# A change to a kernel

A Trainium2 kernel in Tile. Each change is traced through the code before it is run; then its result is given, and at the end why.

## The inputs

From the reference program:

~~~python
kernel_name = 'mk_prb_d1_jaxref_r8_3e673c'
~~~

The reference program's inputs, by name, type and shape:

~~~text
L0_attn_x: float32 [8, 512, 128]
L0_attn_ln_g: float32 [128]
L0_attn_ln_b: float32 [128]
L0_attn_combine_w: float32 [128, 256]
L0_attn_combine_b: float32 [128]
L0_attn_f_in_w: float32 [512, 128]
L0_attn_f_conv_w: float32 [256, 4]
L0_attn_f_conv_b: float32 [256]
L0_attn_f_x_w: float32 [40, 256]
L0_attn_f_dt_w: float32 [256, 8]
L0_attn_f_dt_b: float32 [256]
L0_attn_f_A_log: float32 [256, 16]
L0_attn_f_D: float32 [256]
L0_attn_f_out_w: float32 [128, 256]
L0_attn_b_in_w: float32 [512, 128]
L0_attn_b_conv_w: float32 [256, 4]
L0_attn_b_conv_b: float32 [256]
L0_attn_b_x_w: float32 [40, 256]
L0_attn_b_dt_w: float32 [256, 8]
L0_attn_b_dt_b: float32 [256]
L0_attn_b_A_log: float32 [256, 16]
L0_attn_b_D: float32 [256]
L0_attn_b_out_w: float32 [128, 256]
L0_ffn_router_w: float32 [8, 128]
L0_ffn_gate_w: float32 [8, 352, 128]
L0_ffn_up_w: float32 [8, 352, 128]
L0_ffn_down_w: float32 [8, 128, 352]
~~~

## The kernel

This version passes the check below. Parts that the changes do not touch are left out, as marked.

~~~python
from collections import defaultdict
from contextlib import ExitStack
from types import SimpleNamespace
import concourse.bass as bass
import concourse.tile as tile
from concourse import mybir
from concourse._compat import with_exitstack
from concourse.masks import make_identity
F32 = mybir.dt.float32
BF16 = mybir.dt.bfloat16
I32 = mybir.dt.int32
AF = mybir.ActivationFunctionType
ALU = mybir.AluOpType
AX = mybir.AxisListType
P = 128
EPS = 1e-5
DIRS = ("f", "b")
L, D, DI, R, NS, KC, E = 512, 128, 256, 8, 16, 4, 8
NH, NJ = DI // P, L // P
BY_ACT = (1, 3, 5, 7, 9, 11, 13, 15)
FIRST_BY_ACT = (3, 5, 7, 11, 13, 15)
LAST_BY_ACT, LAST_C = BY_ACT + (4, 6, 10, 12, 14), (11, 13, 15)
ROWS, ROW_C, ROW_DT = 3 * NS, 64, 96
NX = ROW_DT + R
def columns():
    at, n = {}, 0
# ... lines 27 to 38 left out
        at[k] = slice(n, n + w)
# ... lines 40 to 42 left out
def block_kernel(ctx: ExitStack, tc: tile.TileContext, a: dict, out: bass.AP):
    nc = tc.nc
    x = a["x"]
    NB = x.shape[0]
    NT = NB * NJ
    NC = a["expert_w"].shape[2] // (3 * P)
    NK = NT + E - 1
    PS = bass.MemoryType.PSUM
    def pool(name, bufs, **k):
        return ctx.enter_context(tc.tile_pool(name=name, bufs=bufs, **k))
    const, big, tmp = pool("const", 1), pool("big", 1), pool("tmp", 1)
    two, stp, rep, ffn = pool("two", 2), pool("stp", 4), pool("rep", 6), pool("ffn", 4)
    ps_y, ps_b = pool("ps_y", 1, space=PS), pool("ps_b", 4, space=PS)
    ps_mm = pool("ps_mm", 2, space=PS)
    dram = pool("dram", 1, space=bass.MemoryType.DRAM)
    def mm(shape, name):
        return ps_mm.tile(shape, F32, tag="mm", name=name)
    def term(shape, name):
        return ps_b.tile(shape, F32, tag="b", name=name)
    xt = big.tile([P, NT, D], F32, name="xt")
    at, width = columns()
    pk = const.tile([P, width], F32, name="pk")
    cuts = [0, at["f", "conv_w"].start, at["b", "in"].start, at["f", "out"].start, width]
    for b in range(NB):
        nc.sync.dma_start(
            xt[:, b * NJ : (b + 1) * NJ, :], x[b].rearrange("(j p) h -> p j h", p=P)
        )
    for lo, hi in zip(cuts, cuts[1:]):
        nc.scalar.dma_start(pk[:, lo:hi], a["pack"][:, lo:hi])
    def halves(k, n):
        return pk[:, at[k]].rearrange("p (h n) -> p h n", n=n)
    rout = pk[:, at["rout"]]
    comb = halves("comb", D)
    comb_b = pk[0:1, at["comb_b"]]
    w = {}
    for i, d in enumerate(DIRS):
        w[d, "in"] = pk[:, at[d, "in"]]
        w[d, "out"] = pk[:, at[d, "out"]]
        w[d, "dt"] = halves("dt", DI)[ROW_DT : NX + 1, i, :]
        for k, n in (("conv_w", KC), ("conv_b", 1), ("A_log", NS), ("D", 1), ("x", NX)):
            w[d, k] = halves((d, k), n)
    eps = const.tile([P, 1], F32, name="eps")
    nc.gpsimd.memset(eps, EPS)
    ident = const.tile([P, P], F32, name="ident")
    make_identity(nc, ident)
    exch = const.tile([P, P], F32, name="exch")
    nc.gpsimd.memset(exch, 0.0)
    nc.gpsimd.affine_select(
        out=exch, in_=exch, compare_op=ALU.not_equal, fill=1.0,
        base=-(P - 1), pattern=[[1, P]], channel_multiplier=1,
    )
    cdt = const.tile([P, L], F32, name="cdt")
    nc.gpsimd.memset(cdt[ROW_DT:], 1.0)
    before = const.tile([P, P], F32, name="before")
    nc.gpsimd.memset(before, 1.0)
    nc.gpsimd.affine_select(
        out=before, in_=before, compare_op=ALU.is_gt, fill=0.0,
        base=0, pattern=[[1, P]], channel_multiplier=-1,
    )
    ones = const.tile([P, P], F32, name="ones")
    nc.gpsimd.memset(ones, 1.0)
    ramp = const.tile([P, NK + 1], F32, name="ramp")
    nc.gpsimd.iota(
        ramp, pattern=[[1, NK + 1]], base=0, channel_multiplier=0,
        allow_small_or_imprecise_dtypes=True,
    )
    steps = const.tile([P, NT], F32, name="steps")
    nc.gpsimd.tensor_scalar_mul(steps, ramp[:, :NT], float(P))
    begins = const.tile([P, E], F32, name="begins")
    nc.gpsimd.memset(begins, 0.0)
    desc = const.tile([P, E], F32, name="desc")
    nc.gpsimd.iota(
        desc, pattern=[[-1, E]], base=E, channel_multiplier=0,
        allow_small_or_imprecise_dtypes=True,
    )
    sel = const.tile([ROWS, NS, P], BF16, name="sel")
    empty = const.tile([P, D + 1], F32, name="empty")
    nc.gpsimd.memset(empty, 0.0)
    nc.gpsimd.iota(
        empty[:, D:], pattern=[[0, 1]], base=NT * P, channel_multiplier=1,
        allow_small_or_imprecise_dtypes=True,
    )
    def weights(d):
        A = const.tile([P, NH, NS], F32, name=f"{d}_A")
        nc.scalar.activation(A, w[d, "A_log"], AF.Exp)
        nc.scalar.mul(A, A, -1.0)
        w[d, "A"] = A
        dd = const.tile([P, NH, P], F32, name=f"{d}_dd")
        for h in range(NH):
            nc.gpsimd.tensor_scalar_mul(dd[:, h, :], ident, w[d, "D"][:, h, :])
        w[d, "dd"] = dd
    def selector():
        nothing = const.tile([P, 1], F32, name="nothing")
        nc.vector.memset(nothing, 0.0)
        for k in range(3):
            nc.gpsimd.affine_select(
                out=sel,
                in_=sel if k else nothing[:ROWS].unsqueeze(2).to_broadcast([ROWS, NS, P]), compare_op=ALU.not_equal, fill=1.0,
                base=-k * NS, pattern=[[-1, NS], [0, P]], channel_multiplier=1,
            )
    def project_weights(d, di):
        mo = const.tile([P, NH, D], F32, name=f"{d}_mo")
        p = mm([P, NH, D], f"pm_{d}")
        for h in range(NH):
            nc.tensor.matmul(
                p[:, h, :], w[d, "out"][:, h * P : (h + 1) * P], comb[:, di, :],
                start=True, stop=True,
            )
        w[d, "mo"] = mo
        return lambda: nc.scalar.copy(mo, p)
    mv = const.tile([P, NT, 2], F32, name="mv")
    rs = const.tile([P, NT], F32, name="rs")
    rs2 = const.tile([P, NT], F32, name="rs2")
    var = const.tile([P, NT], F32, name="var")
    nw = const.tile([P, NT], F32, name="nw")
    xn = {}
    more = const.tile([P, NT], F32, name="more")
    less = const.tile([P, NT], F32, name="less")
    both = const.tile([P, NT], F32, name="both")
    off = const.tile([P, NT], F32, name="off")
    def stats(t):
        st = two.tile([P, 6], F32, tag="st", name=f"st_{t}", bufs=4)
        nc.vector.bn_stats(st, xt[:, t, :])
        nc.vector.bn_aggr(mv[:, t, :], st)
    def inverse_root(dst, src, bias):
        nc.scalar.activation(dst, src, AF.Ln, bias=bias)
        nc.scalar.activation(dst, dst, AF.Exp, scale=-0.5)
    def newton(eng, dst, src, tmp_):
        eng.tensor_mul(tmp_, dst, dst)
        eng.tensor_mul(tmp_, tmp_, src)
        eng.tensor_scalar(tmp_, tmp_, -0.5, 1.5, ALU.mult, ALU.add)
        eng.tensor_mul(dst, dst, tmp_)
    def roots(lo, hi):
        k = slice(lo, hi)
        eng = nc.gpsimd if lo else nc.vector
# ... lines 178 to 194 left out
    def first_norm(t):
        if t % 8 == 0:
            xn[t // 8] = ffn.tile([P, 8, D + 1], F32, tag="we", name=f"xn_{t}", bufs=5)
# ... lines 198 to 201 left out
        dst = xn[t // 8][:, t % 8, :D]
# ... lines 203 to 210 left out
    GROUP = 4
    M = {}
    def logits(b):
        if b == 0:
            room = ffn.tile([P, GROUP * NC * P], F32, tag="g", name="room", bufs=1)
# ... lines 216 to 225 left out
    def turned(b):
        M["xnT", b] = two.tile([P, L], F32, name=f"xnT_{b}", tag="xnT", bufs=1)
        nc.scalar.copy(M["xnT", b], M["pt", b])
    def logits_mm(b):
        p = M["pl", b] = mm([P, NJ, E], f"pl_{b}")
        for j in range(NJ):
            nc.tensor.matmul(
                p[:, j, :], M["xnT", b][:, j * P : (j + 1) * P], rout, start=True, stop=True
            )
    def logits_end(b):
        nc.scalar.copy(M["pl"][:, b * NJ : (b + 1) * NJ, :], M["pl", b])
    def arrange():
        pl = M["pl"]
        def largest(src):
            mx = mm([P, NT], "mx")
            nc.vector.tensor_reduce(mx, src, AX.X, ALU.max)
            return mx.unsqueeze(2).to_broadcast([P, NT, E])
# ... lines 243 to 267 left out
        count, tiles, ends = (small[:, i] for i in range(3))
# ... lines 269 to 283 left out
        whose = const.tile([P, NK + 1], F32, name="whose")
        nc.vector.tensor_reduce(whose, past, AX.X, ALU.add)
        M["whose"] = const.tile([P, NK + 1], I32, name="whose_i")
# ... lines 287 to 293 left out
        mx = const.tile([P, NT], F32, name="mx")
        nc.vector.tensor_reduce(mx, rank, AX.X, ALU.add)
        yield
        M["row"] = const.tile([P, NT], I32, name="row_i")
        nc.gpsimd.tensor_copy(M["row"], mx)
    sorted_in = dram.tile([NK * P, D + 1], F32, name="sorted_in")
    by_token = dram.tile([(NT + 1) * P, D], F32, name="by_token")
    def clear(k):
        n = min(GROUP, NK - k)
        nc.sync.dma_start(
            sorted_in[k * P : (k + n) * P, :].rearrange("(k p) h -> p k h", p=P),
            empty.unsqueeze(1).to_broadcast([P, n, D + 1]),
        )
    def scatter(t):
        i = nc.gpsimd.indirect_dma_start(
            sorted_in[:, :], bass.IndirectOffsetOnAxis(ap=M["row"][:, t : t + 1], axis=0),
            xn[t // 8][:, t % 8, :], None,
        )
        tc.add_to_no_dep_group("scatter", i.ins)
    T, G = {}, {}
    def expert_load(k):
        e = nc.sync.value_load(M["whose"][0:1, k : k + 1], min_val=0, max_val=E - 1)
        T[k] = ffn.tile([P, 3, NC, P], F32, tag="we", name=f"we_{k}", bufs=5)
        nc.sync.dma_start(
            T[k].rearrange("p g c i -> p (g c i)"),
            a["expert_w"][bass.ds(e, 1), :, :].rearrange("o p k -> p (o k)"),
        )
    def rows_of(ks, t):
        return t[ks[0] * P : (ks[-1] + 1) * P, :].rearrange("(k p) h -> p k h", p=P)
    def tokens_load(ks):
        t = G[ks[0], "x"] = ffn.tile(
            [P, GROUP, D + 1], F32, tag="xe", name=f"xe_{ks[0]}", bufs=1
        )
        nc.sync.dma_start(t[:, : len(ks), :], rows_of(ks, sorted_in))
    def expert_in(ks):
        p = G[ks[0], "p"] = mm([P, GROUP, P], f"pxe_{ks[0]}")
        for i in range(len(ks)):
            nc.tensor.transpose(p[:, i, :], G[ks[0], "x"][:, i, :D], ident)
    def expert_in_end(ks):
        t = ffn.tile([P, GROUP, P], F32, tag="xeT", name=f"xeT_{ks[0]}", bufs=1)
        nc.scalar.copy(t[:, : len(ks)], G[ks[0], "p"][:, : len(ks)])
        G[ks[0], "xT"] = t
        G[ks[0], "to"] = two.tile([P, GROUP], I32, tag="to", name=f"to_{ks[0]}")
        nc.gpsimd.tensor_copy(G[ks[0], "to"][:, : len(ks)], G[ks[0], "x"][:, : len(ks), D])
    def pieces(ks, b):
        return range(4 * b, min(4 * b + 4, len(ks) * NC))
    def expert_mm(ks, b, which):
        p = G[ks[0], which, b] = mm([P, 4, P], f"pg_{ks[0]}{which}{b}")
        for q in pieces(ks, b):
            i, c = divmod(q, NC)
            nc.tensor.matmul(
                p[:, q - 4 * b, :], T[ks[i]][:, which, c, :], G[ks[0], "xT"][:, i, :],
                start=True, stop=True,
            )
    def part_of_g(ks, b):
        q = pieces(ks, b)
        g = G[ks[0], "g"].rearrange("p k c i -> p (k c) i")
        return g[:, q[0] : q[-1] + 1], len(q)
    def expert_gate_end(ks, b):
        if b == 0:
            G[ks[0], "g"] = ffn.tile(
                [P, GROUP, NC, P], F32, tag="g", name=f"g_{ks[0]}", bufs=1
            )
        g, n = part_of_g(ks, b)
        nc.scalar.copy(g, G[ks[0], 0, b][:, :n])
    def expert_silu(ks):
        g = G[ks[0], "g"][:, : len(ks)]
        nc.scalar.activation(g, g, AF.Silu)
    def expert_up_end(ks, b):
        g, n = part_of_g(ks, b)
        nc.vector.tensor_mul(g, g, G[ks[0], 1, b][:, :n])
    def expert_down(ks, part):
        if part == 0:
            G[ks[0], "p"] = mm([P, GROUP, D], f"pde_{ks[0]}")
        p = G[ks[0], "p"]
        for i, k in list(enumerate(ks))[2 * part : 2 * part + 2]:
            for c in range(NC):
                nc.tensor.matmul(
                    p[:, i, :], G[ks[0], "g"][:, i, c, :], T[k][:, 2, c, :],
                    start=(c == 0), stop=(c == NC - 1),
                )
    def expert_down_end(ks):
        ye = ffn.tile([P, GROUP, D], F32, tag="ye", name=f"ye_{ks[0]}", bufs=1)
        nc.scalar.copy(ye[:, : len(ks)], G[ks[0], "p"][:, : len(ks)])
        G[ks[0], "y"] = ye
    def send(ks, i):
        d = nc.gpsimd.indirect_dma_start(
            by_token[:, :],
            bass.IndirectOffsetOnAxis(ap=G[ks[0], "to"][:, i : i + 1], axis=0),
            G[ks[0], "y"][:, i, :], None,
        )
        tc.add_to_no_dep_group("send", d.ins)
    def fetch(b):
        t = G["out", b] = ffn.tile(
            [P, NJ, D], F32, tag=("xe", "xeT", "ye")[b % 3], name=f"moe_{b}", bufs=1
        )
        nc.sync.dma_start(
            t, by_token[b * L : (b + 1) * L, :].rearrange("(j p) h -> p j h", p=P)
        )
    def fetch_end(b):
        xs = xt[:, b * NJ : (b + 1) * NJ, :]
        nc.gpsimd.tensor_add(xs, xs, G["out", b])
    units = [(b, d) for b in range(NB) for d in DIRS]
    S = {}
    C = [{} for _ in units]
    def prepare(v):
        b, d = units[v]
        eng = nc.gpsimd if v else nc.vector
        here = v in (1, 3, 4, 5)
        ends_log = v in (4, 5)
        bank = mm if v else term
        c = C[v]
        cw, cb = w[d, "conv_w"], w[d, "conv_b"]
        def norm():
            S[b] = tmp.tile([P, NJ, D], F32, tag="xm", name=f"xm_{b}")
            for j in range(NJ):
                t = b * NJ + j
                nc.scalar.activation(
                    S[b][:, j, :], xt[:, t, :], AF.Identity,
                    bias=off[:, t : t + 1], scale=both[:, t : t + 1],
                )
        def residual():
            for t in range(b * NJ, (b + 1) * NJ):
                nc.gpsimd.tensor_scalar(
                    xt[:, t, :], xt[:, t, :], more[:, t : t + 1], less[:, t : t + 1],
                    ALU.mult, ALU.add,
                )
        def turn():
            p = c["p"] = bank([P, L], f"ptm_{v}")
            for j in range(NJ):
                dst = p[:, j * P : (j + 1) * P]
                if d == "f":
                    nc.tensor.transpose(dst, S[b][:, j, :], ident)
                else:
                    nc.tensor.matmul(dst, S[b][:, NJ - 1 - j, :], exch, start=True, stop=True)
        def turn_end():
            c["xin"] = tmp.tile([P, L], F32, name=f"xin_{v}", tag="xin")
            nc.scalar.activation(
                c["xin"], c["p"], AF.Identity, bias=pk[:, at["ln_b"]], scale=pk[:, at["ln_g"]]
            )
        def inner(h):
            p = c["pi", h] = bank([P, L], f"pi_{v}{h}")
            nc.tensor.matmul(
                p, w[d, "in"][:, h * P : (h + 1) * P], c["xin"], start=True, stop=True
            )
        def inner_end(h):
            if h == 0:
                c["acc"] = tmp.tile([P, NH, L], F32, tag="q", name=f"acc_{v}")
            nc.scalar.activation(
                c["acc"][:, h, :], c["pi", h], AF.Identity,
                bias=cb[:, h, :], scale=cw[:, h, KC - 1 : KC],
            )
        def conv(hs=range(NH)):
            for k in range(1, KC):
                for h in hs:
                    nc.vector.scalar_tensor_tensor(
                        c["acc"][:, h, k:], c["pi", h][:, : L - k],
                        cw[:, h, KC - 1 - k : KC - k], c["acc"][:, h, k:], ALU.mult, ALU.add,
                    )
        def gates(k):
            p = c["pz", k] = bank([P, 2, DI], f"pz_{v}{k}")
            for j in range(2):
                t = (k * 2 + j) * P
                nc.tensor.matmul(
                    p[:, j, :], c["xin"][:, t : t + P], w[d, "in"][:, DI:],
                    start=True, stop=True,
                )
        def silu():
            c["z"] = two.tile([P, NJ, DI], F32, tag="z", name=f"z_{v}")
            c["u"] = two.tile([P, NH, L], F32, tag="u", name=f"u_{v}")
            for h in range(NH):
                nc.scalar.activation(c["u"][:, h, :], c["acc"][:, h, :], AF.Silu)
            for k in range(2):
                nc.scalar.activation(c["z"][:, 2 * k : 2 * k + 2, :], c["pz", k], AF.Silu)
        def after_silu():
            nc.scalar.preload_act_table_set("natural_log_exp_and_others")
        def proj():
            p = c["px"] = bank([P, L], f"px_{v}")
            for h in range(NH):
                nc.tensor.matmul(
                    p[:NX], w[d, "x"][:, h, :], c["u"][:, h, :],
                    start=(h == 0), stop=(h == NH - 1),
                )
        def tokens_b():
            p = c["pbt"] = bank([P, NJ, NS], f"pbt_{v}")
            for j in range(NJ):
                nc.tensor.transpose(
                    p[:, j, :], cdt[:NS, j * P : (j + 1) * P], ident[:NS, :NS]
                )
        def proj_end():
            nc.scalar.copy(cdt[:NX], c["px"][:NX])
            c["cd"] = dram.tile([NS, L], F32, tag="cd", name=f"cd_{v}", bufs=3)
            nc.sync.dma_start(c["cd"], cdt[ROW_C : ROW_C + NS])
            c["bc"] = two.tile([ROWS, L], BF16, tag="bc", name=f"bc_{v}")
            c["rest"] = tmp.tile([2 * NS, L], F32, tag="rest", name=f"rest_{v}")
            nc.scalar.copy(c["bc"], c["px"][:ROWS])
        def tokens_b_end():
            c["bt"] = two.tile([P, NJ, NS], F32, tag="bt", name=f"bt_{v}")
            nc.scalar.copy(c["bt"], c["pbt"])
        def split(k):
            m = (2 - k) * NS
            src = c["rest"] if k else cdt
            eng.tensor_sub(c["rest"][:m], src[:m], c["bc"][:m])
        def split_end(k):
            m = (2 - k) * NS
            nc.scalar.copy(c["bc"][:m], c["rest"][:m])
        def steps_of(h):
            p = c["pd", h] = bank([P, L], f"pd_{v}{h}")
            nc.tensor.matmul(
                p, w[d, "dt"][:, h * P : (h + 1) * P], cdt[ROW_DT : NX + 1],
                start=True, stop=True,
            )
        def size(h):
            if h == 0:
                c["q"] = tmp.tile([P, NH, L], F32, tag="q", name=f"q_{v}")
            nc.scalar.activation(c["q"][:, h, :], c["pd", h], AF.Abs)
        def powers(k=slice(0, NH)):
            if k.start == 0:
                c["ln"] = tmp.tile([P, NH, L], F32, tag="yt", name=f"ln_{v}")
            q = c["q"][:, k]
            nc.scalar.activation(q, q, AF.Exp, scale=-1.0)
            nc.scalar.activation(c["ln"][:, k], q, AF.Ln, bias=1.0)
        def lost(k=slice(0, NH)):
            if k.start == 0:
                c["w"] = tmp.tile([P, NH, L], F32, tag="w", name=f"w_{v}")
            if v == 0:
                nc.vector.tensor_scalar(
                    c["w"][:, k], c["q"][:, k], 1.0, 1.0, ALU.add, ALU.subtract
                )
            else:
                nc.vector.scalar_tensor_tensor(
                    c["w"], c["q"], 1.0,
                    c["one"].unsqueeze(2).to_broadcast([P, NH, L]), ALU.add, ALU.subtract,
                )
        def one():
            c["one"] = mm([P, 1], f"one_{v}")
            nc.tensor.matmul(c["one"], ones[0:1, :], ones[0:1, 0:1], start=True, stop=True)
        def log1p(k=slice(0, NH)):
            x, y = c["w"][:, k], c["ln"][:, k]
            eng.tensor_sub(x, c["q"][:, k], x)
            if not ends_log:
                eng.tensor_add(x, x, y)
        def delta(h):
            if h == 0:
                c["delta"] = two.tile([P, NH, L], F32, tag="delta", name=f"delta_{v}")
                c["du"] = two.tile([P, NH, L], F32, tag="du", name=f"du_{v}")
# ... lines 540 to 548 left out
        def times_u(h):
            if not here:
                eng.tensor_mul(c["du"][:, h, :], c["delta"][:, h, :], c["u"][:, h, :])
        def tokens_du(h):
            p = c["pdu", h] = mm([P, NJ, P], f"pdu_{v}{h}")
            for j in range(NJ):
                nc.tensor.transpose(
                    p[:, j, :], c["du"][:, h, j * P : (j + 1) * P], ident
                )
        def tokens_du_end(h):
            if h == 0:
                c["dut"] = two.tile([P, NJ, DI], F32, tag="dut", name=f"dut_{v}")
            nc.scalar.copy(c["dut"][:, :, h * P : (h + 1) * P], c["pdu", h])
        do = lambda f, *k: lambda: f(*k)
        if v == 0:
            return SimpleNamespace(**{
                k: f for k, f in locals().items() if callable(f)
            })
        first = [(-4 if v == 2 else -6, "ev2", norm), (0, "ev", residual)] if d == "f" else []
        return first + [
            (-1, "pe", turn), (0, "ev", turn_end),
            (0, "pe", do(inner, 0)), (0, "pe", do(inner, 1)),
            (1, "ev", do(inner_end, 0)), (1, "ev", do(inner_end, 1)),
            (2, "dv", conv),
            (2, "pe", do(gates, 0)), (2, "pe", do(gates, 1)),
            (3, "ev2", silu), (3, "ev2", after_silu),
            (4, "pe", proj), (5, "ev", proj_end),
            (5, "pe", tokens_b), (6, "ev", tokens_b_end),
            (6, "pe", do(steps_of, 0)), (6, "pe", do(steps_of, 1)),
            (7, "ev", do(size, 0)), (7, "ev", do(size, 1)),
            (6, "ev", do(split, 0)), (8, "ev2", do(split_end, 0)),
            (9, "ev2", do(split, 1)), (11, "ev2", do(split_end, 1)),
            (7, "ev", powers), (7, "pe0", one), (8, "dv", lost), (9, "ev", log1p),
            (10, "pe", do(steps_of, 0)), (11, "dv", do(delta, 0)),
            (11, "pe", do(steps_of, 1)), (12, "dv", do(delta, 1)),
            (12, "ev", do(times_u, 0)), (13, "ev", do(times_u, 1)),
            (12, "pe", do(tokens_du, 0)), (13, "ev", do(tokens_du_end, 0)),
            (13, "pe", do(tokens_du, 1)), (14, "ev", do(tokens_du_end, 1)),
        ]
    K = defaultdict(dict)
    NSTEP = len(units) * NS
    def part(s):
        u, n = divmod(s, NS)
        return units[u], n, C[u], K[s]
    def by_act(s):
        sets = {0: FIRST_BY_ACT, len(units) - 1: LAST_BY_ACT}
        return s % NS in sets.get(s // NS, BY_ACT)
    def c_in_psum(s):
        return s >= NSTEP - NS and s % NS in LAST_C
    def decay(s):
        if s >= NSTEP:
            return
        (b, d), n, c, k = part(s)
        k["dA"] = stp.tile([P, NH, L], F32, tag="dA", name=f"dA_{s}")
# ... lines 603 to 607 left out
        if c_in_psum(s):
            return
        k["cs"] = rep.tile([P, L], F32, tag="cs", name=f"cs_{s}")
        nc.sync.dma_start(k["cs"], c["cd"][n : n + 1, :].to_broadcast([P, L]))
    def scaled(s):
        if s >= NSTEP or not by_act(s):
            return
        _, n, c, k = part(s)
        k["dbt"] = two.tile([P, NJ, DI], F32, tag="dbt", name=f"dbt_{s}")
        for j in range(NJ):
            nc.scalar.activation(
                k["dbt"][:, j, :], c["dut"][:, j, :], AF.Copy,
                scale=c["bt"][:, j, n : n + 1],
            )
    def spread(s, h):
        if s >= NSTEP:
            return
        _, n, c, k = part(s)
        k["b", h] = ps_b.tile([P, L], F32, tag="b", name=f"b_{s}{h}")
        if by_act(s):
            for j in range(NJ):
                nc.tensor.transpose(
                    k["b", h][:, j * P : (j + 1) * P],
                    k["dbt"][:, j, h * P : (h + 1) * P], ident,
                )
        elif h == 0:
            nc.tensor.matmul(k["b", 0], sel[:, n, :], c["bc"], start=True, stop=True)
    def product(s, h):
        if s >= NSTEP or by_act(s):
            return
        _, n, c, k = part(s)
        nc.vector.tensor_mul(k["b", h], c["du"][:, h, :], k["b", 0])
    def scan(s, h):
        _, n, c, k = part(s)
        if h == 0:
            k["hs"] = stp.tile([P, NH, L], F32, tag="hs", name=f"hs_{s}", bufs=6)
        nc.vector.tensor_tensor_scan(
            k["hs"][:, h, :], k["dA"][:, h, :], k["b", h], 0.0, ALU.mult, ALU.add
        )
    def spread_c(s):
        if s >= NSTEP or not c_in_psum(s):
            return
        n, k = s % NS, K[s]
        k["cs"] = mm([P, L], f"c_{s}")
        row = slice(ROW_C, ROW_C + NS)
        nc.tensor.matmul(
            k["cs"], ident[row, ROW_C + n : ROW_C + n + 1].to_broadcast([NS, P]), cdt[row],
            start=True, stop=True,
        )
    def times_c(s):
        k = K[s]
        if c_in_psum(s):
            for h in range(NH):
                nc.vector.tensor_mul(k["hs"][:, h, :], k["hs"][:, h, :], k["cs"])
        else:
            nc.gpsimd.tensor_mul(
                k["hs"], k["hs"], k["cs"].unsqueeze(1).to_broadcast([P, NH, L])
            )
    def sum_up(s):
        if not 0 <= s < NSTEP:
            return
        (b, d), n, c, k = part(s)
        if n == 0:
            c["py"] = ps_y.tile([P, NJ, DI], F32, tag="y", name=f"py_{s}")
        def add_up(j, h, block, weight, **kw):
            nc.tensor.matmul(
                c["py"][:, j, h * P : (h + 1) * P],
                block[:, h, j * P : (j + 1) * P], weight, skip_group_check=True, **kw,
            )
        for h in range(NH):
            for j in range(NJ):
                add_up(
                    j, h, k["hs"], ident, is_transpose=True,
                    start=(n == 0 and j % (NJ // 2) == 0 and h == 0), stop=(n == NS - 1),
                )
        if 0 <= n - 5 < NJ * NH:
            j, h = divmod(n - 5, NH)
            add_up(j, h, c["u"], w[d, "dd"][:, h, :], start=False, stop=False)
        del K[s]
    def conclude(v):
        b, d = units[v]
        c = C[v]
        def gate(ks=range(0, NJ, 2)):
            if "yt" not in c:
                c["yt"] = tmp.tile([P, NJ, DI], F32, tag="yt", name=f"yt_{v}")
            for k in ks:
                nc.vector.tensor_mul(
                    c["yt"][:, k : k + 2], c["py"][:, k : k + 2], c["z"][:, k : k + 2]
                )
        def turned(dst, j, h):
            if d == "f":
                nc.tensor.transpose(dst, c["yt"][:, j, h * P : (h + 1) * P], ident)
            else:
                nc.tensor.matmul(
                    dst, c["yt"][:, NJ - 1 - j, h * P : (h + 1) * P], exch,
                    start=True, stop=True,
                )
        def block(y, h, j):
            return y[:, h, j, :] if len(y.shape) == 4 else y[:, h, j * P : (j + 1) * P]
        def back(h):
            p = c["pyb", h] = mm([P, L], f"pyb_{v}{h}")
            for j in range(NJ):
                turned(p[:, j * P : (j + 1) * P], j, h)
        def back_end(h):
            if h == 0:
                c["y"] = tmp.tile([P, NH, L], F32, tag="y", name=f"y_{v}")
            nc.scalar.copy(c["y"][:, h, :], c["pyb", h])
        def project(js=range(NJ), whole=True):
            if whole or js[0] == 0:
                c["po"] = mm([P, NJ, D], f"po_{v}_{js[0]}")
            p = c["po"]
            for j in js:
                for h in range(NH):
                    nc.tensor.matmul(
                        p[:, j, :], block(c["y"], h, j), w[d, "mo"][:, h, :],
                        start=(h == 0 and (d == "b" or j == js[0])),
                        stop=(d == "b" and h == NH - 1), skip_group_check=(d == "f"),
                    )
            if d == "f":
                nc.tensor.matmul(
                    p[:, js[0] : js[-1] + 1, :], ones[0:1, :],
                    comb_b.unsqueeze(1).to_broadcast([1, len(js), D]),
                    start=False, stop=True, skip_group_check=True,
                )
        def total(js=range(NJ)):
            xs = xt[:, b * NJ + js[0] : b * NJ + js[-1] + 1, :]
            nc.vector.tensor_add(xs, c["po"][:, js[0] : js[-1] + 1], xs)
        def by_pairs():
            y = tmp.tile([P, NJ, NH, P], F32, tag="y", name=f"y_{v}")
            c["y"] = y.rearrange("p j h t -> p h j t")
            pairs = [range(k, k + 2) for k in range(0, NJ, 2)]
            for i, js in enumerate(pairs):
                gate((NJ - 2 - js[0],) if d == "b" else (js[0],))
                p = c["pyb", i] = mm([P, 2, NH, P], f"pyb_{v}{i}")
                for j in js:
                    for h in range(NH):
                        turned(p[:, j - js[0], h, :], j, h)
                copy = nc.scalar.copy if i == 0 else nc.vector.tensor_copy
                copy(y[:, js[0] : js[-1] + 1], p)
            for js in pairs:
                project(js)
                total(js)
                nc.sync.dma_start(
                    out[b].rearrange("(j p) h -> p j h", p=P)[:, js[0] : js[-1] + 1, :],
                    xt[:, b * NJ + js[0] : b * NJ + js[-1] + 1, :],
                )
        if v == len(units) - 1:
            return [(2, "dv", by_pairs)]
        do = lambda f, *k: lambda: f(*k)
        return [
            (2, "dv", gate),
            (3, "pe2", do(back, 0)), (4, "ev", do(back_end, 0)),
            (4, "pe2", do(back, 1)), (5, "ev", do(back_end, 1)),
            (7, "pe", do(project, range(2), False)),
            (8, "pe", do(project, range(2, NJ), False)), (9, "dv", total),
        ]
    def store(b):
        nc.sync.dma_start(
            out[b].rearrange("(j p) h -> p j h", p=P), xt[:, b * NJ : (b + 1) * NJ, :]
        )
    plan = defaultdict(list)
    def add(step, kind, f):
        plan[step, kind].append(f)
    def run(step, kind):
        for f in plan.pop((step, kind), ()):
            f()
    first = prepare(0)
    for v in range(1, len(units)):
        for n, kind, f in prepare(v):
            add((v - 1) * NS + n, kind, f)
    for v in range(len(units)):
        for n, kind, f in conclude(v):
            add((v + 1) * NS + n, kind, f)
    XN = (0, 9, 11, 13, NS, NS + 4, NS + 7, NS + 9)
    for t in range(NJ, NT):
        add(XN[t // NJ], "ev2", lambda t=t: first_norm(t))
    for t in range(NJ):
        add(0, "ev2", lambda t=t: first_norm(t))
    add(1, "ev", first.residual)
    add(3, "ev2", lambda: weights("b"))
    for b in range(NB):
        m = (7, 10, 12, 14, NS + 2, NS + 8, NS + 9, NS + 11)[b]
        add(m, "pe2", lambda b=b: logits(b))
        add(m + 1, "ev2", lambda b=b: turned(b))
        m = (8, 11, 13, 15, NS + 5, NS + 9, NS + 10, NS + 12)[b]
# ... lines 793 to 805 left out
    for g, ks in enumerate(groups):
# ... lines 807 to 809 left out
        for b in range(-(-len(ks) * NC // 4)):
            m = o + (13, 14, 14)[b]
            add(m, "pe2", lambda ks=ks, b=b: expert_mm(ks, b, 0))
            add(m + 1, "ev", lambda ks=ks, b=b: expert_gate_end(ks, b))
            m = o + NS + (3, 8, 9)[b]
            add(m, "pe2" if b else "pe0", lambda ks=ks, b=b: expert_mm(ks, b, 1))
            add(m + 1, "dv", lambda ks=ks, b=b: expert_up_end(ks, b))
        add(o + 9, "ev", lambda ks=ks: tokens_load(ks))
        add(o + 12, "pe2", lambda ks=ks: expert_in(ks))
        add(o + 13, "ev", lambda ks=ks: expert_in_end(ks))
        add(o + NS + 3, "ev", lambda ks=ks: expert_silu(ks))
        for h in range(2):
            add(o + NS + 10 + h, "pe2", lambda ks=ks, h=h: expert_down(ks, h))
        add(o + NS + 12, "late", lambda ks=ks: expert_down_end(ks))
        for i in range(len(ks)):
            at_ = 2 * NS + 2 + i // 2 if g < len(groups) - 1 else NS + 13 + i
            add(o + at_, "ev2", lambda ks=ks, i=i: send(ks, i))
    o = (begin + len(groups)) * NS + NS + 1
    for b in range(NB):
        add(o + b, "ev", lambda b=b: fetch(b))
        add(o + 3 + b, "ev", lambda b=b: fetch_end(b))
        if b < NB - 1:
            add(max(o + 4 + b, (2 * b + 2) * NS + 10), "ev", lambda b=b: store(b))
    for k in range(0, NK, GROUP):
        add(3 + k // GROUP, "ev", lambda k=k: clear(k))
    for t in range(NJ):
        stats(t)
    nc.scalar.preload_act_table_set("natural_log_exp_and_others")
    for _ in roots(0, NJ):
        pass
    weights("f")
    selector()
    ends = [project_weights(d, di) for di, d in enumerate(DIRS)]
    first.norm()
    first.turn()
    first.turn_end()
    for end in ends:
        end()
    for t in range(NJ, 5 * NJ):
        stats(t)
    for h in range(NH):
        first.inner(h)
        first.inner_end(h)
        first.conv((h,))
    for h in range(NH):
        first.gates(h)
    for t in range(5 * NJ, NT):
        stats(t)
    rest_of = roots(NJ, NT)
    first.silu()
    first.after_silu()
    next(rest_of)
    first.proj()
    first.proj_end()
    first.tokens_b()
    next(rest_of)
    first.split(0)
    first.split_end(0)
    next(rest_of)
    AHEAD = 3
    for h in range(NH):
        k = slice(h, h + 1)
        first.steps_of(h)
        first.size(h)
        first.powers(k)
        if h == 0:
            first.split(1)
            first.split_end(1)
            first.tokens_b_end()
        first.lost(k)
        first.log1p(k)
        first.delta(h)
        first.times_u(h)
    for _ in rest_of:
        pass
# ... lines 885 to 889 left out
    for h in range(NH):
        first.tokens_du(h)
    decay(1)
    for h in range(NH):
        first.tokens_du_end(h)
    scaled(1)
    for h in range(NH):
# ... lines 897 to 900 left out
    for s in range(NSTEP + 3):
        run(s, "ev")
        run(s, "ev2")
        decay(s + AHEAD)
        scaled(s + 3)
        run(s, "late")
        if s < NSTEP:
            scan(s, 0)
# ... lines 909 to 925 left out
def kernel(**inputs):
# ... lines 927 to 929 left out
    pre, ff = "L0_attn_", "L0_ffn_"
    src = {"x": inputs[pre + "x"]}
    dtype = src["x"].dtype
    at, width = columns()
    pack = np.zeros((P, width), dtype)
    def put(key, v):
        pack[:, at[key]] = np.asarray(v).reshape(P, -1)
    def by_half(v):
        v = np.asarray(v)
        return v.reshape(NH, P, -1).transpose(1, 0, 2)
    put("ln_g", inputs[pre + "ln_g"])
    put("ln_b", inputs[pre + "ln_b"])
    put("rout", np.asarray(inputs[ff + "router_w"]).T)
    put("comb", np.asarray(inputs[pre + "combine_w"]).T.reshape(2, P, D).transpose(1, 0, 2))
    for i, d in enumerate(DIRS):
        v = {k: np.asarray(inputs[f"{pre}{d}_{k}"]) for k in (
            "in_w", "conv_w", "conv_b", "x_w", "dt_w", "dt_b", "A_log", "D", "out_w"
        )}
# ... lines 948 to 950 left out
        put((d, "out"), v["out_w"])
        xw = np.zeros((DI, NX), dtype)
        for k in range(3):
            xw[:, k * NS : (k + 1) * NS] = v["x_w"][R : R + NS].T
        xw[:, ROW_C : ROW_C + NS] = v["x_w"][R + NS :].T
        xw[:, ROW_DT:] = v["x_w"][:R].T
        put((d, "x"), by_half(xw))
        c = slice(at["dt"].start + i * DI, at["dt"].start + (i + 1) * DI)
        pack[ROW_DT:NX, c] = v["dt_w"].T
        pack[NX, c] = v["dt_b"]
    pack[0, at["comb_b"]] = inputs[pre + "combine_b"]
    src["pack"] = pack
    gate, up, down = (np.asarray(inputs[ff + k]) for k in ("gate_w", "up_w", "down_w"))
    n_e, I, H = gate.shape
    n = -(-I // P)
    ew = np.zeros((n_e, P, 3, n, P), gate.dtype)
    ew[:, :, 0].reshape(n_e, P, n * P)[..., :I] = gate.transpose(0, 2, 1)
    ew[:, :, 1].reshape(n_e, P, n * P)[..., :I] = up.transpose(0, 2, 1)
    for c in range(n):
        piece = down[:, :, c * P : (c + 1) * P].transpose(0, 2, 1)
        ew[:, : piece.shape[1], 2, c] = piece
    src["expert_w"] = ew.reshape(n_e, P, -1)
    nc = bacc.Bacc("TRN2", target_bir_lowering=False, num_devices=1)
    arrays, aps = {}, {}
    for name, v in src.items():
        arrays[f"in_{name}"] = v = np.ascontiguousarray(v)
        aps[name] = nc.dram_tensor(
            f"in_{name}", v.shape, mybir.dt.from_np(v.dtype), kind="ExternalInput"
        ).ap()
    out = nc.dram_tensor("out", src["x"].shape, F32, kind="ExternalOutput").ap()
    with tile.TileContext(nc, schedule_with_timeline_sim=True) as tc:
        with tc.manual_schedule():
            block_kernel(tc, aps, out)
    r = run_bass_kernel_spmd(nc, [arrays], core_ids=[0])
    return r.results[0]["out"]
~~~

## The check

Each version is built for the chip and then run in the instruction-level simulator with its race detector on. The run must end, and the outputs must be finite and agree with the reference within bounds. A version can fail by a data race, a semaphore race, a deadlock, NaN or inf, wrong values, a read of memory that it has not written, or a refusal by the build. The simulator fills memory that was never written with NaN and refuses most reads of bytes that still belong to an earlier tile. Tile gives a tile its slot at its first write; tiles of one tag take their slots in the order in which the code first writes them, while other ready work may be reordered; a deadlock over slots is found when the kernel is built.

## Change 1, to the kernel above

~~~diff
--- before.py
+++ after.py
@@ -73,7 +73,10 @@
         return pk[:, at[k]].rearrange("p (h n) -> p h n", n=n)
     rout = pk[:, at["rout"]]
     comb = halves("comb", D)
-    comb_b = pk[0:1, at["comb_b"]]
+    comb_b = pk[0:3, at["comb_b"]]
+    bias = comb_b.bitcast(BF16).rearrange("p (n two) -> p n two", two=2)[:, :, 1]
+    one_row = const.tile([3, P], BF16, name="one_row")
+    nc.gpsimd.memset(one_row, 1.0)
     w = {}
     for i, d in enumerate(DIRS):
         w[d, "in"] = pk[:, at[d, "in"]]
@@ -140,6 +143,9 @@
                 in_=sel if k else nothing[:ROWS].unsqueeze(2).to_broadcast([ROWS, NS, P]), compare_op=ALU.not_equal, fill=1.0,
                 base=-k * NS, pattern=[[-1, NS], [0, P]], channel_multiplier=1,
             )
+    def bias_pieces():
+        for m in (2, 1):
+            nc.gpsimd.tensor_sub(comb_b[:m], comb_b[:m], bias[:m])
     def project_weights(d, di):
         mo = const.tile([P, NH, D], F32, name=f"{d}_mo")
         p = mm([P, NH, D], f"pm_{d}")
@@ -450,21 +456,19 @@
                         c["acc"][:, h, k:], c["pi", h][:, : L - k],
                         cw[:, h, KC - 1 - k : KC - k], c["acc"][:, h, k:], ALU.mult, ALU.add,
                     )
-        def gates(k):
-            p = c["pz", k] = bank([P, 2, DI], f"pz_{v}{k}")
-            for j in range(2):
-                t = (k * 2 + j) * P
-                nc.tensor.matmul(
-                    p[:, j, :], c["xin"][:, t : t + P], w[d, "in"][:, DI:],
-                    start=True, stop=True,
-                )
+        def gates(h):
+            p = c["pz", h] = bank([P, L], f"pz_{v}{h}")
+            nc.tensor.matmul(
+                p, w[d, "in"][:, DI + h * P : DI + (h + 1) * P], c["xin"],
+                start=True, stop=True,
+            )
         def silu():
-            c["z"] = two.tile([P, NJ, DI], F32, tag="z", name=f"z_{v}")
+            c["z"] = two.tile([P, NH, L], F32, tag="z", name=f"z_{v}")
             c["u"] = two.tile([P, NH, L], F32, tag="u", name=f"u_{v}")
             for h in range(NH):
                 nc.scalar.activation(c["u"][:, h, :], c["acc"][:, h, :], AF.Silu)
-            for k in range(2):
-                nc.scalar.activation(c["z"][:, 2 * k : 2 * k + 2, :], c["pz", k], AF.Silu)
+            for h in range(NH):
+                nc.scalar.activation(c["z"][:, h, :], c["pz", h], AF.Silu)
         def after_silu():
             nc.scalar.preload_act_table_set("natural_log_exp_and_others")
         def proj():
@@ -687,63 +691,58 @@
     def conclude(v):
         b, d = units[v]
         c = C[v]
-        def gate(ks=range(0, NJ, 2)):
+        def leave(copy=nc.scalar.copy, js=range(NJ)):
             if "yt" not in c:
                 c["yt"] = tmp.tile([P, NJ, DI], F32, tag="yt", name=f"yt_{v}")
-            for k in ks:
-                nc.vector.tensor_mul(
-                    c["yt"][:, k : k + 2], c["py"][:, k : k + 2], c["z"][:, k : k + 2]
-                )
+            k = slice(js[0], js[-1] + 1)
+            copy(c["yt"][:, k], c["py"][:, k])
         def turned(dst, j, h):
-            if d == "f":
-                nc.tensor.transpose(dst, c["yt"][:, j, h * P : (h + 1) * P], ident)
-            else:
-                nc.tensor.matmul(
-                    dst, c["yt"][:, NJ - 1 - j, h * P : (h + 1) * P], exch,
-                    start=True, stop=True,
-                )
-        def block(y, h, j):
-            return y[:, h, j, :] if len(y.shape) == 4 else y[:, h, j * P : (j + 1) * P]
+            nc.tensor.transpose(dst, c["yt"][:, j, h * P : (h + 1) * P], ident)
         def back(h):
             p = c["pyb", h] = mm([P, L], f"pyb_{v}{h}")
             for j in range(NJ):
                 turned(p[:, j * P : (j + 1) * P], j, h)
-        def back_end(h):
+        def gate(h):
             if h == 0:
                 c["y"] = tmp.tile([P, NH, L], F32, tag="y", name=f"y_{v}")
-            nc.scalar.copy(c["y"][:, h, :], c["pyb", h])
+            y = c["y"][:, h, :] if d == "f" else c["y"][:, h, ::-1]
+            nc.vector.tensor_mul(y, c["pyb", h], c["z"][:, h, :])
         def project(js=range(NJ), whole=True):
-            if whole or js[0] == 0:
+            new = whole or js[0] == 0
+            if new:
                 c["po"] = mm([P, NJ, D], f"po_{v}_{js[0]}")
             p = c["po"]
+            if new and d == "f":
+                nc.tensor.matmul(
+                    p, one_row, bias.unsqueeze(1).to_broadcast([3, NJ, D]),
+                    start=True, stop=False, skip_group_check=True,
+                )
             for j in js:
                 for h in range(NH):
                     nc.tensor.matmul(
-                        p[:, j, :], block(c["y"], h, j), w[d, "mo"][:, h, :],
-                        start=(h == 0 and (d == "b" or j == js[0])),
-                        stop=(d == "b" and h == NH - 1), skip_group_check=(d == "f"),
+                        p[:, j, :], c["y"][:, h, j * P : (j + 1) * P], w[d, "mo"][:, h, :],
+                        start=(d == "b" and h == 0), stop=(h == NH - 1),
+                        skip_group_check=(d == "f"),
                     )
-            if d == "f":
-                nc.tensor.matmul(
-                    p[:, js[0] : js[-1] + 1, :], ones[0:1, :],
-                    comb_b.unsqueeze(1).to_broadcast([1, len(js), D]),
-                    start=False, stop=True, skip_group_check=True,
-                )
         def total(js=range(NJ)):
             xs = xt[:, b * NJ + js[0] : b * NJ + js[-1] + 1, :]
             nc.vector.tensor_add(xs, c["po"][:, js[0] : js[-1] + 1], xs)
         def by_pairs():
-            y = tmp.tile([P, NJ, NH, P], F32, tag="y", name=f"y_{v}")
-            c["y"] = y.rearrange("p j h t -> p h j t")
+            c["y"] = tmp.tile([P, NH, L], F32, tag="y", name=f"y_{v}")
+            blocks = lambda t: t.rearrange("p h (j t) -> p j h t", t=P)
             pairs = [range(k, k + 2) for k in range(0, NJ, 2)]
-            for i, js in enumerate(pairs):
-                gate((NJ - 2 - js[0],) if d == "b" else (js[0],))
-                p = c["pyb", i] = mm([P, 2, NH, P], f"pyb_{v}{i}")
+            late = pairs[::-1]
+            for i, js in enumerate(late):
+                leave(nc.vector.tensor_copy if i else nc.scalar.copy, js)
+            for i, js in enumerate(late):
+                k = slice(js[0], js[-1] + 1)
+                p = mm([P, 2, NH, P], f"pyb_{v}{i}")
                 for j in js:
                     for h in range(NH):
                         turned(p[:, j - js[0], h, :], j, h)
-                copy = nc.scalar.copy if i == 0 else nc.vector.tensor_copy
-                copy(y[:, js[0] : js[-1] + 1], p)
+                nc.vector.tensor_mul(
+                    blocks(c["y"][:, :, ::-1])[:, k], p, blocks(c["z"])[:, k]
+                )
             for js in pairs:
                 project(js)
                 total(js)
@@ -755,9 +754,9 @@
             return [(2, "dv", by_pairs)]
         do = lambda f, *k: lambda: f(*k)
         return [
-            (2, "dv", gate),
-            (3, "pe2", do(back, 0)), (4, "ev", do(back_end, 0)),
-            (4, "pe2", do(back, 1)), (5, "ev", do(back_end, 1)),
+            (2, "late", leave),
+            (3, "pe2", do(back, 0)), (4, "dv", do(gate, 0)),
+            (4, "pe2", do(back, 1)), (5, "dv", do(gate, 1)),
             (7, "pe", do(project, range(2), False)),
             (8, "pe", do(project, range(2, NJ), False)), (9, "dv", total),
         ]
@@ -839,6 +838,7 @@
         pass
     weights("f")
     selector()
+    bias_pieces()
     ends = [project_weights(d, di) for di, d in enumerate(DIRS)]
     first.norm()
     first.turn()
@@ -958,7 +958,7 @@
         c = slice(at["dt"].start + i * DI, at["dt"].start + (i + 1) * DI)
         pack[ROW_DT:NX, c] = v["dt_w"].T
         pack[NX, c] = v["dt_b"]
-    pack[0, at["comb_b"]] = inputs[pre + "combine_b"]
+    pack[:3, at["comb_b"]] = inputs[pre + "combine_b"]
     src["pack"] = pack
     gate, up, down = (np.asarray(inputs[ff + k]) for k in ("gate_w", "up_w", "down_w"))
     n_e, I, H = gate.shape
~~~

### Trace

1. The hunks, in order.
 - `comb_b` widens to `pk[0:3, ...]`. `bias` is a bf16 view of its high halves, and `one_row` is a new [3,128] bf16 const tile.
 - `bias_pieces` subtracts in place on GpSimd, on rows 0-1 and then row 0.
 - `gates(h)` now yields channel-major `pz` of [P, L]. `z` becomes [P, NH, L], under the same tag `z` in pool `two`.
 - `conclude`: `leave` copies `py` to `yt`, `back` transposes into `pyb` (tag `mm`), and `gate(h)` multiplies `pyb` by `z`. `project` opens with the bias matmul, and `by_pairs` is reordered.
 - Plan entries: `leave` at 2 "late", `gate` at 4 and 5 "dv". The `back_end` copies go.
 - A call of `bias_pieces()`, and `pack[:3, ...]` on the host.

2. Bias split: are the three rows written, and is the sum right? The host fills rows 0-2 with `combine_b`, and the `pk` DMAs carry all 128 partitions. For m=2, rows 0 and 1 become b minus trunc(b). For m=1, row 0 loses the truncated part of that remainder. The high halves of rows 2, 1 and 0 are then the first, second and third pieces, about 8 bits each, 24 in all. Each subtraction reads and writes the same element in the same partition, and partitions 0-2 belong to one Q7 core. `one_row` is memset before use. The values hold.

3. Bias matmul: K=3, M=128, N = 4*128 = 512 fp32, one 2 KiB bank. Both operands are bf16, in SBUF, from partition 0. `start=True` over the whole bank clears the bits and overwrites, and later matmuls with `start=False` add. The second call, with `js=range(2, NJ)` and `whole=False`, has `new` false, so no second clear occurs. For d "b", `start` at h=0 for each j clears the bank's bits again, but the earlier blocks have finished by then and their data stays, as the Trainium skill's page on PSUM states (bits are cleared, not data). Sound.

4. Orientation: does `z` match `pyb`? `gates(h)` gives `w[:, DI+h*P...].T @ xin`, i.e. 128 channels by 512 tokens, in the scan's time order. The transposes of `yt` give channel by time in that same order. For "b", the write through `c["y"][:, h, ::-1]` turns time back. In `by_pairs`, the reversed view goes through `blocks`, so pair k of scan time lands in mirrored positions. `late` starts with the last scan-time pair, which becomes the first natural pair. Values agree.

5. `leave` at "late": could it read `py` before the last `sum_up`? `late` runs before `scan(s, 0)`, and the place of `sum_up` lies in lines left out. Its guard `0 <= s < NSTEP`, with a loop reaching NSTEP+2, fits a lag of 2, which would put the last sum one step earlier. The call is not shown, so this stays undecided and carries no weight.

6. Lifetime of `z`: which tile takes which slot? Pool `two` has `bufs` 2, and tag `z` has no override. `z_0` is written in the prelude by `first.silu()`. `prepare(v)` is added at `(v - 1) * NS + n`, so `z_1` is written at step 0+3 = 3 and `z_2` at step 16+3 = 19, kind "ev2". `conclude(0)` is added at `(0 + 1) * NS + n`. Before the change, its `gate` read `z_0` at step 18, ahead of 19. Now `(4, "dv", do(gate, 0))` reads `z_0` at step 20 and `(5, "dv", do(gate, 1))` at step 21. So the first write of `z_2` needs the slot of `z_0`, whose last read comes two steps later in the code. `z_1` cannot give way either: unit 1's `conclude` lies at step 32 onward.

7. Can the write of `z_2` simply wait on ACT until `gate(1)` has run on DVE? The scans of steps 19 to 21 take `dA` and `dbt` emitted three steps ahead (`decay(s + AHEAD)`, `scaled(s + 3)`), before step 19's `silu`. `leave` at step 18 is also earlier on ACT. On those lines alone the wait might be met, so the PSUM side decides.

8. PSUM tag `mm`: `ps_mm` has 2 slots. For v=2, `bank = mm`. At step 18, kind "pe", `gates(0)` and `gates(1)` first write `pz_20` and `pz_21`. These are consecutive `mm` tiles from the same function list, and each is a full 2 KiB bank. Both are read only by `silu` at step 19, in `nc.scalar.activation(c["z"][:, h, :], c["pz", h], AF.Silu)`. `pyb_00` comes from `back(0)` at step 19 "pe2", so it is a later tile of the same tag than `pz_20` and `pz_21`. It needs a slot that one of those leaves.

9. The cycle, followed round: the `z_2` write waits for release of `z_0`. That waits for `gate(0)` and `gate(1)` at steps 20 and 21, which read `pyb_00` and `pyb_01`. Those transposes need an `mm` slot. Any other `mm` tile between them in code order would queue in the same tag and cannot free the two `pz` banks. Both `pz` banks are held until the `silu` that writes `z_2`, the write the chain started from. No link can be reordered: tiles of a tag get slots in the order of their first writes, and `gate` truly reads `pyb`.

10. Does anything escape it? Extra `mm` slots: `bufs` is 2. Another `z` slot: none. Fewer units: `stats` runs to `5 * NJ` and then on to `NT`, so more than five batches exist and unit 2 is present. The same pattern repeats for each v with a unit v+2.

11. Remaining places: `yt` (tag shared with `ln`) is read by `back` at steps 19 and 20, before `ln_2` at step 23, so its slot is free in time. The tag `y` stays within `conclude`. `by_pairs` for the last unit reads its own `z` with no later `z` tile, and each vector multiply has one PSUM input.

12. Weighing: the slot cycle over `z` and `mm` is certain on every schedule and would be found while building, ahead of any run. The place of `leave` is only a possible fault behind it. The forecast is a deadlock.

Verdict before the run: it deadlocks (chance of passing: 4 in 100).

### Result

The version deadlocked.

~~~text
DeadlockException: Deadlock detected!
Tile pt_4_1146 (needed by I-1147, InstMatmult from kernel.py::229) is waiting for a slot of tag 'mm' of pool 'ps_mm' (bufs=2); all of that tag's slots are held by pz_20_1142, pz_21_1144.
Tile z_2_1151 (needed by I-1155, InstActivation from kernel.py::471) is waiting for a slot of tag 'z' of pool 'two' (bufs=2); all of that tag's slots are held by z_0_323, z_1_524.
If the tiles on a line above must be live at the same time, raise bufs= for their tag or give some of them another tag.
  line 981, in kernel: with tile.TileContext(nc, schedule_with_timeline_sim=True) as tc:
~~~

## Trying a fix

Steps 6 to 9 found it: z_2_1151 waits while z_0_323 and z_1_524 hold tag 'z', and pz_20_1142 and pz_21_1144 hold 'mm' against pt_4_1146. A third 'z' slot breaks the cycle; `y` moves to the `du` slots, one of them idle then, to offset 4096 bytes.

~~~diff
--- before.py
+++ after.py
@@ -464,5 +464,5 @@
             )
         def silu():
-            c["z"] = two.tile([P, NH, L], F32, tag="z", name=f"z_{v}")
+            c["z"] = two.tile([P, NH, L], F32, tag="z", name=f"z_{v}", bufs=3)
             c["u"] = two.tile([P, NH, L], F32, tag="u", name=f"u_{v}")
             for h in range(NH):
@@ -705,5 +705,5 @@
         def gate(h):
             if h == 0:
-                c["y"] = tmp.tile([P, NH, L], F32, tag="y", name=f"y_{v}")
+                c["y"] = two.tile([P, NH, L], F32, tag="du", name=f"y_{v}")
             y = c["y"][:, h, :] if d == "f" else c["y"][:, h, ::-1]
             nc.vector.tensor_mul(y, c["pyb", h], c["z"][:, h, :])
@@ -729,5 +729,5 @@
             nc.vector.tensor_add(xs, c["po"][:, js[0] : js[-1] + 1], xs)
         def by_pairs():
-            c["y"] = tmp.tile([P, NH, L], F32, tag="y", name=f"y_{v}")
+            c["y"] = two.tile([P, NH, L], F32, tag="du", name=f"y_{v}")
             blocks = lambda t: t.rearrange("p h (j t) -> p j h t", t=P)
             pairs = [range(k, k + 2) for k in range(0, NJ, 2)]
~~~

`z_2` gets its own slot at step 19, and `z_3` at step 35 finds `z_0` released since step 21. `y_0` lives from step 20 to 24, after the last use of `du_0` and before the first write of `du_2` at step 28, so the SBUF total stays level. The risks left are `pyb` waiting on DVE inside the unprinted step order, the place of `leave`, and the reversed views. They make a pass likely, not certain. Chance of passing: 77 in 100.

The patched version passed the check.

The pass confirms that the patch cures the cycle with a third `z` slot; the patched version was not run on a chip. The move of `y` to tag `du` was not tested alone, so its need for space is unproven. It gives up the separate slot of `y`: `y` and `du` tiles now queue for the same two slots. The place of `leave` rested on left-out lines, and the check accepts it.

## Why change 1 failed

The deciding rule, given with the check, is that tiles of a tag take their slots in the code order of their first writes. Before the change, `(2, "dv", gate)` of `conclude(0)` read `z_0` at step 18, one step before `silu` first writes `z_2`, and read `c["py"]` directly. So two `z` slots were enough, and that read needed no new `mm` tile.

On a chip. The build stops while the instructions are being ordered, so no program exists and nothing reaches a chip.

The trace in hindsight. The forecast was right, and steps 6, 8 and 9 decided it. Step 9 covered the tile in between only as "Any other `mm` tile"; the message names it, `pt_4`. Step 10's "more than five batches exist" rests on `range(5 * NJ, NT)`; the printed shape of `L0_attn_x`, [8, 512, 128], gives eight, and unit 2 needs only two. Step 5 rested on left-out lines about `sum_up`. The failing build did not settle that doubt; the patched version keeps `(2, "late", leave)` and passes, so in the check the entry is no fault.

To carry over. When a change makes the last read of a tile whose slot is reused wait for a new tile of a second tag, list the first writes of both tags in code order. Check whether the tile that is to take its slot is written before that read by an instruction whose inputs hold the second tag's slots.
